# # Packing the second layer's first bias into one 33-row rank-2 matmul, and adding filler matmuls before and early in the node loop to keep TensorE clocked up

A Trainium2 kernel in raw Bass, reviewed for correctness before it was run.

## The reference

~~~python
import numpy as np
import jax
import jax.numpy as jnp
def _softmax(x, axis=-1):
    return jax.nn.softmax(x, axis=axis)
def _gelu(x):
    return jax.nn.gelu(x, approximate=True)
def _silu(x):
    return jax.nn.silu(x)
def _sigmoid(x):
    return jax.nn.sigmoid(x)
def _layernorm(x, axis=-1, eps=1e-05):
    m = jnp.mean(x, axis=axis, keepdims=True)
    v = jnp.var(x, axis=axis, keepdims=True)
    return (x - m) / jnp.sqrt(v + eps)
def _scatter_add(tgt, idx, src, axis=0):
    return tgt.at[idx].add(src)
def _segment_sum(src, seg, n):
    return jax.ops.segment_sum(src, seg, n)
kernel_name = 'mk_gnn_resnorm_d2_gnn_r8_e12472'
def setup_inputs(seed: int=0):
    np.random.seed(seed)
    _w = jnp.asarray
    def _rec_inputs():
        import jax
        import jax.numpy as jnp
        _gk = jax.random.key(seed)
        x = -0.0002117 + 1 * jax.random.normal(jax.random.fold_in(_gk, 1), (1250, 512), jnp.float32)
        _s = jax.random.randint(jax.random.fold_in(_gk, 2), (10000,), 0, 1250, jnp.int32)
        _d = jax.random.randint(jax.random.fold_in(_gk, 3), (10000,), 0, 1250, jnp.int32)
        _loop = jnp.arange(1250, dtype=jnp.int32)
        src = jnp.concatenate([_s, _d, _loop])
        dst = jnp.concatenate([_d, _s, _loop])
        _o = jnp.argsort(dst, stable=True)
        src = src[_o]
        dst = dst[_o]
        return (x, src, dst)
    x, src, dst = _rec_inputs()
    def _L0_gnn_setup():
        import jax, jax.numpy as jnp
        import numpy as np
        BN_EPS = 1e-05
        def batch_norm(h, gamma, beta):
            mu = jnp.mean(h, axis=0)
            var = jnp.var(h, axis=0)
            return (h - mu) * jax.lax.rsqrt(var + BN_EPS) * gamma + beta
        key = jax.random.key(seed)
        ks = jax.random.split(key, 6)
        N, E, dim = (6250, 200000, 512)
        hidden = dim * 2
        x = jax.random.normal(ks[0], (N, dim), dtype=jnp.float32)
        edge_index = jax.random.randint(ks[1], (2, E), 0, N, dtype=jnp.int64)
        s1 = 1.0 / np.sqrt(dim)
        s2 = 1.0 / np.sqrt(hidden)
        return {'x': x, 'edge_index': edge_index, 'eps': jnp.float32(0.0), 'W1': jax.random.uniform(ks[2], (dim, hidden), jnp.float32, -s1, s1), 'b1': jnp.zeros((hidden,), jnp.float32), 'g1': jnp.ones((hidden,), jnp.float32), 'be1': jnp.zeros((hidden,), jnp.float32), 'W2': jax.random.uniform(ks[3], (hidden, dim), jnp.float32, -s2, s2), 'b2': jnp.zeros((dim,), jnp.float32), 'g2': jnp.ones((dim,), jnp.float32), 'be2': jnp.zeros((dim,), jnp.float32)}
    _L0_gnn_all = _L0_gnn_setup()
    _L0_gnn_in = {k: v for k, v in _L0_gnn_all.items() if k in ('eps', 'W1', 'b1', 'g1', 'be1', 'W2', 'b2', 'g2', 'be2')}
    del _L0_gnn_all
    def _L1_gnn_setup():
        import jax, jax.numpy as jnp
        import numpy as np
        N = 6250
        E = 50000
        D_IN = 512
        D_HID = 256
        D_OUT = 512
        key = jax.random.key(seed)
        k1, k2, k3, k4 = jax.random.split(key, 4)
        x = jax.random.normal(k1, (N, D_IN), dtype=jnp.float32)
        edge_index = jax.random.randint(k2, (2, E), 0, N, dtype=jnp.int64)
        W1 = jax.random.normal(k3, (D_IN, D_HID), dtype=jnp.float32) * (1.0 / np.sqrt(D_IN))
        b1 = jnp.zeros((D_HID,), dtype=jnp.float32)
        W2 = jax.random.normal(k4, (D_HID, D_OUT), dtype=jnp.float32) * (1.0 / np.sqrt(D_HID))
        b2 = jnp.zeros((D_OUT,), dtype=jnp.float32)
        return {'x': x, 'edge_index': edge_index, 'W1': W1, 'b1': b1, 'W2': W2, 'b2': b2}
    _L1_gnn_all = _L1_gnn_setup()
    _L1_gnn_in = {k: v for k, v in _L1_gnn_all.items() if k in ('W1', 'b1', 'W2', 'b2')}
    del _L1_gnn_all
    return {'x': x, 'src': src, 'dst': dst, 'L0_gnn_eps': _L0_gnn_in['eps'], 'L0_gnn_W1': _L0_gnn_in['W1'], 'L0_gnn_b1': _L0_gnn_in['b1'], 'L0_gnn_g1': _L0_gnn_in['g1'], 'L0_gnn_be1': _L0_gnn_in['be1'], 'L0_gnn_W2': _L0_gnn_in['W2'], 'L0_gnn_b2': _L0_gnn_in['b2'], 'L0_gnn_g2': _L0_gnn_in['g2'], 'L0_gnn_be2': _L0_gnn_in['be2'], 'L1_gnn_W1': _L1_gnn_in['W1'], 'L1_gnn_b1': _L1_gnn_in['b1'], 'L1_gnn_W2': _L1_gnn_in['W2'], 'L1_gnn_b2': _L1_gnn_in['b2']}
def reference(x, src, dst, L0_gnn_eps, L0_gnn_W1, L0_gnn_b1, L0_gnn_g1, L0_gnn_be1, L0_gnn_W2, L0_gnn_b2, L0_gnn_g2, L0_gnn_be2, L1_gnn_W1, L1_gnn_b1, L1_gnn_W2, L1_gnn_b2):
    import jax
    import jax.numpy as jnp
    def _L0_gnn_ref(x, edge_index, eps, W1, b1, g1, be1, W2, b2, g2, be2):
        import jax, jax.numpy as jnp
        import numpy as np
        BN_EPS = 1e-05
        def batch_norm(h, gamma, beta):
            mu = jnp.mean(h, axis=0)
            var = jnp.var(h, axis=0)
            return (h - mu) * jax.lax.rsqrt(var + BN_EPS) * gamma + beta
        N = x.shape[0]
        src, dst = (edge_index[0], edge_index[1])
        agg = jax.ops.segment_sum(x[src], dst, num_segments=N)
        h = (1.0 + eps) * x + agg
        h = jax.nn.relu(batch_norm(h @ W1 + b1, g1, be1))
        h = h @ W2 + b2
        h = jax.nn.relu(batch_norm(h, g2, be2))
        return x + h
    def _L1_gnn_ref(x, edge_index, W1, b1, W2, b2):
        import jax, jax.numpy as jnp
        import numpy as np
        N = 6250
        E = 50000
        D_IN = 512
        D_HID = 256
        D_OUT = 512
        h = jax.nn.relu(x @ W1 + b1) @ W2 + b2
        row, col = (edge_index[0], edge_index[1])
        agg = jax.ops.segment_sum(h[col], row, num_segments=h.shape[0])
        return h + agg
    edge_index = jnp.stack([src, dst])
    x = _layernorm(x + _L0_gnn_ref(x, edge_index, L0_gnn_eps, L0_gnn_W1, L0_gnn_b1, L0_gnn_g1, L0_gnn_be1, L0_gnn_W2, L0_gnn_b2, L0_gnn_g2, L0_gnn_be2), axis=-1)
    x = _layernorm(x + _L1_gnn_ref(x, edge_index, L1_gnn_W1, L1_gnn_b1, L1_gnn_W2, L1_gnn_b2), axis=-1)
    return x
_drawn_inputs = setup_inputs
def setup_inputs(seed=0):
    import zlib
    import numpy as np
    out = dict(_drawn_inputs(seed))
    spreads = {'L0_gnn_b1': (0.0, 0.8),
     'L0_gnn_g1': (1.0, 0.2),
     'L0_gnn_be1': (0.0, 0.622),
     'L0_gnn_b2': (0.0, 0.8),
     'L0_gnn_g2': (1.0, 0.2),
     'L0_gnn_be2': (0.0, 0.1),
     'L1_gnn_b1': (0.0, 0.1),
     'L1_gnn_b2': (0.0, 0.1)}
    factors = {}
    for name, (base, spread) in spreads.items():
        noise = np.random.default_rng([zlib.crc32(name.encode()), seed]).standard_normal(out[name].shape)
        drawn = base * np.exp(spread * noise) if base else spread * noise
        out[name] = jnp.asarray(drawn.astype(out[name].dtype))
    for name, factor in factors.items():
        out[name] = (out[name] * factor).astype(out[name].dtype)
    return out
~~~

## The kernel before

This version passed the check below.

Parts that the change does not touch are left out, as marked.

~~~python
from contextlib import ExitStack
import concourse.bass as bass
from concourse import mybir
from concourse.alu_op_type import AluOpType as ALU
F32 = mybir.dt.float32
F32R = mybir.dt.float32r
BF16 = mybir.dt.bfloat16
I32 = mybir.dt.int32
ACT = mybir.ActivationFunctionType
AX_X = mybir.AxisListType.X
P = 128
EPS = 1e-5
BANK = 512
def cdiv(a, b):
    return -(-a // b)
def gnn_kernel(nc, x, src, dst, eps, w1, b1, g1, be1, w2, b2, g2, be2, lw1, lb1, lw2, lb2, out, a_spill):
    N, D = x.shape
    (E,) = src.shape
    H = w1.shape[1]
    L = lw1.shape[1]
    NT = cdiv(N, P)
    rows = [min(P, N - P * k) for k in range(NT)]
    DT, HT, LT = D // P, H // P, L // P
    WIN = 10
    NW = N // WIN
    RUN = 2 * P
    WG = 5
    NG = NW // WG
    KEYS = NT * WIN
    GCOLS = WG * KEYS
    ER = NW
    EC = E // ER
    assert N % WIN == 0 and NW % WG == 0 and E % ER == 0 and GCOLS <= BANK and NW <= P
    CH = [(0, 250), (250, 750), (750, 1250)]
    CHG = [5, 15, 25]
    assert CH[-1][1] == N and all(g * WG * WIN == c[1] for g, c in zip(CHG, CH))
    last_order = [1, 2, 0]
    BT = HT + DT
    BIG = 4096.0
    ctx = ExitStack()
    with ctx:
        def sem(name):
            return ctx.enter_context(nc.semaphore(name))
        base = cdiv(nc.sbuf_base, 64) * 64
        KB = 1024
# ... lines 46 to 48 left out
        R_W = R_W1S + DT * H * 4
        assert R_W >= R_H0 + 2 * DT * N * 4
        R_HOT = R_W + 32 * KB
        R_MISC = R_HOT + 2 * cdiv(N * 4, 64) * 64
# ... lines 53 to 67 left out
        AT = at("AT", [P, NT, N], F32R, R_AT)
        h0h = [at(f"h0h{c}", [P, DT, c1 - c0], F32R, R_H0 + 2 * DT * c0 * 4) for c, (c0, c1) in enumerate(CH)]
        h0l = [at(f"h0l{c}", [P, DT, c1 - c0], F32R, R_H0 + DT * (c0 + c1) * 4) for c, (c0, c1) in enumerate(CH)]
        wh = at("wh", [P, HT, DT * P], F32R, R_W)
        wl = at("wl", [P, HT, DT * P], F32R, R_W + 16 * KB)
        hot_s = [at(f"hot_s{i}", [P, WG, P, 2], BF16, R_HOT + i * 4608) for i in range(2)]
# ... lines 74 to 84 left out
        A = [at("A0", [P, 8, N], F32R, R_X2), at("A1", [P, NT - 8, N], F32R, R_AT)]
# ... lines 86 to 94 left out
        TMP = [R_W]
# ... lines 96 to 118 left out
        lo_i = tmp("lo_i", [P, RUN], I32)
        lo_f = tmp("lo_f", [P, RUN], F32)
        key0 = tmp("key0", [P, RUN], F32)
        key = tmp("key", [P, RUN], F32)
        n_out = tmp("n_out", [P, 1], F32)
        par_r = tmp("par_r", [P, P], F32)
        ident = misc("ident", [P, P], F32)
        iota2 = misc("iota2", [P, P, 2], BF16)
        keyT = misc("keyT", [P, NW, 2], BF16)
        loT = misc("loT", [P, NW, 2], BF16)
        win_col = misc("win_col", [P, 1], F32)
        ones = misc("ones", [P, 1], F32)
        one_r = misc("one_r", [1, P], F32R)
        flag = misc("flag", [1, 1], I32)
        eps_in = misc("eps_in", [P, 1], F32)
        asked = misc("asked", [1, 1], F32)
        eps1 = misc("eps1", [P, 1], F32)
        diag = misc("diag", [P, P], F32)
        epsc = misc("epsc", [P, 1], F32)
        par = misc("par", [P, 3 * BT], F32)
        lb1r = misc("lb1r", [1, L], F32)
        lb1h = misc("lb1h", [1, L], F32R)
        lb1l = misc("lb1l", [1, L], F32R)
        b2_all = misc("b2_all", [P, D], F32)
        deg1 = misc("deg1", [P, NT], F32)
        stats = misc("stats", [P, 18], F32)
        mv = misc("mv", [P, 2], F32)
        std = misc("std", [P, 1], F32)
        rstd = misc("rstd", [P, 1], F32)
        col = misc("col", [P, 4], F32)
        ln_s = misc("ln_s", [P, NT, 6], F32)
        ln_mv = misc("ln_mv", [P, NT, 2], F32)
        ln_m = misc("ln_m", [P, NT, 2], F32)
        ln_q = misc("ln_q", [P, NT], F32)
        ln_std = misc("ln_std", [P, NT], F32)
# ... lines 154 to 156 left out
        xtl = at("xtl", [P, 2, D], F32R, R_H0 + DT * N * 4 + 4 * KB)
        stage = [at(f"stage{i}", [P, BANK], F32, R_X + (16 + 2 * i) * KB) for i in range(2)]
        stage += [u32[:, :, :].rearrange("p a b -> p (a b)")]
        stage += [misc(f"stage{i}", [P, BANK], F32) for i in range(3, 5)]
        assert cursor[0] <= nc.sbuf_usable_end, (cursor[0], nc.sbuf_usable_end)
        ps = ctx.enter_context(nc.psum_tensor("ps", [P, 8, BANK], F32))
        dst_in, prev_in, src_in, eps_in_s, par_in, lb1_in, b2_in = (
            sem(n) for n in ("dst_in", "prev_in", "src_in", "eps_in_s", "par_in", "lb1_in", "b2_in"))
        x_in, x_in2, w1_in, w2_in, lw_in, x_again = (sem(n) for n in ("x_in", "x_in2", "w1_in", "w2_in", "lw_in", "x_again"))
        stored = sem("stored")
        spilled = [sem(f"spilled{i}") for i in range(len(stage))]
        A_in = [sem(f"A_in{i}") for i in range(cdiv(NT, 2))]
        runs_asked = sem("runs_asked")
        prev_set, const, ident_set = sem("prev_set"), sem("const"), sem("ident_set")
        dve = sem("dve")
        pool = sem("pool")
        rowsel, rowed, start_set, run_d_in, run_s_in = (
            sem(n) for n in ("rowsel", "rowed", "start_set", "run_d_in", "run_s_in"))
        keys_set, keys_T, counted, flag_set, par_T, par_set, diag_set = (
            sem(n) for n in ("keys_set", "keys_T", "counted", "flag_set", "par_T", "par_set", "diag_set"))
        xh_set, xl_set, w1h_set, w1l_set = (sem(n) for n in ("xh_set", "xl_set", "w1h_set", "w1l_set"))
        hot, built, AT_set = sem("hot"), sem("built"), sem("AT_set")
        gen_hot, gen_used, gen_sum, gen_copied = (
            sem(n) for n in ("gen_hot", "gen_used", "gen_sum", "gen_copied"))
        h0_sum, h0h_set, h0l_set = sem("h0_sum"), sem("h0h_set"), sem("h0l_set")
        z_sum, z_part, var_set, std_set, aff_set, act_set = (
            sem(n) for n in ("z_sum", "z_part", "var_set", "std_set", "aff_set", "act_set"))
        a1h_set, a1l_set, a1l_last, w2h_set, w2l_set, deg_set = (
            sem(n) for n in ("a1h_set", "a1l_set", "a1l_last", "w2h_set", "w2l_set", "deg_set"))
        lwh_set, lwl_set = sem("lwh_set"), sem("lwl_set")
        h2_T, ln_var, ln_std_s, ln_aff, x1_set, x1_T, xth_set, xtl_set = (
            sem(n) for n in ("h2_T", "ln_var", "ln_std_s", "ln_aff", "x1_set", "x1_T", "xth_set", "xtl_set"))
        u_sum, u32_set, uh_set, ul_set = (sem(n) for n in ("u_sum", "u32_set", "uh_set", "ul_set"))
        late_T, late_set = sem("late_T"), sem("late_set")
        loops_set, A_T, A_act, A_dve, a1_first_used = (
            sem(n) for n in ("loops_set", "A_T", "A_act", "A_dve", "a1_first_used"))
        v_sum, vh_set, vl_set, base_set = sem("v_sum"), sem("vh_set"), sem("vl_set"), sem("base_set")
        y_sum, ln2_mean, ln2_var, ln2_std, ln2_aff, out_even, out_odd = (
            sem(n) for n in ("y_sum", "ln2_mean", "ln2_var", "ln2_std", "ln2_aff", "out_even", "out_odd"))
        full = P * (N // P)
        half = NT // 2
        RING = 6
# ... lines 199 to 204 left out
        AQ = N // BANK
        LATE = AQ * BANK // P
        W_LATE = N - P * LATE
        NJ = NT * AQ
        JT = 4
        assert NJ // JT == HT // 2 + 1 and NJ % JT == 0 and NJ % len(stage) == 0 and LATE == HT and NT % 2 == 0
        VB = cdiv(LT * N, BANK)
# ... lines 212 to 232 left out
        NI = len(CH) * DT
# ... lines 234 to 240 left out
        tail_units = units[(len(CH) - 1) * per:]
        items_after = [[i for i, k in lot if k == NT - 1] for lot in slot_units]
        block = ctx.enter_context(nc.Block())
        @block.sync
        def _(sp):
            sp.dma_start(dst_i[0:ER, :], dst.rearrange("(p f) -> p f", p=ER)).then_inc(dst_in, 16)
            sp.wait_ge(prev_set, 1)
            with nc.allow_non_contiguous_dma("one column of the edge rows"):
                sp.dma_start(prev_i[1:ER, :], dst.rearrange("(p f) -> p f", p=ER)[0:ER - 1, EC - 1:EC]
                             ).then_inc(prev_in, 16)
            sp.dma_start(xs[:, 0:half, :], x[0:half * P, :].rearrange("(t p) d -> p t d", p=P)).then_inc(x_in, 16)
            sp.dma_start(src_i[0:ER, :], src.rearrange("(p f) -> p f", p=ER)).then_inc(src_in, 16)
            sp.dma_start(lb1r[:, :], lb1.rearrange("(o d) -> o d", o=1)).then_inc(lb1_in, 16)
            sp.wait_ge(runs_asked, 1)
            sp.dma_start(xs[:, half:NT - 1, :], x[half * P:full, :].rearrange("(t p) d -> p t d", p=P)
                         ).then_inc(x_in2, 16)
            sp.dma_start(xs[0:rows[-1], NT - 1, :], x[full:N, :]).then_inc(x_in2, 16)
            sp.dma_start(w1s[:, :, :], w1.rearrange("(k p) n -> p k n", p=P)).then_inc(w1_in, 16)
            sp.dma_start(b2_all[:, :], lb2.rearrange("(o d) -> o d", o=1).broadcast_to([P, D])).then_inc(b2_in, 16)
            sp.wait_ge(h0_sum, NI)
            sp.dma_start(w2s[:, :, :], w2.rearrange("(k p) n -> p k n", p=P)).then_inc(w2_in, 16)
            for j in range(NJ):
                sp.wait_ge((A_act, A_dve)[j % 2], j // 2 + 1)
                kd = j // AQ
                c0, c1 = part_cols(j)
# ... lines 266 to 290 left out
            sp.wait_ge(src_in, 16)
        @block.gpsimd
        def _(pl):
            n = [0]
            def link(ins):
                n[0] += 1
                ins.then_inc(pool, 1)
                pl.wait_ge(pool, n[0])
            nc.gpsimd.memset(prev_i[:, :], -1).then_inc(prev_set, 1)
            nc.gpsimd.iota(win_row[:, :], pattern=[[WIN, NW]], base=0, channel_multiplier=0,
                           allow_small_or_imprecise_dtypes=True).then_inc(const, 1)
            nc.gpsimd.iota(win_col[:, :], pattern=[[0, 1]], base=0, channel_multiplier=WIN,
                           allow_small_or_imprecise_dtypes=True).then_inc(const, 1)
            nc.gpsimd.memset(dst_f[:, EC:EC + 1], float(EC)).then_inc(const, 1)
            nc.gpsimd.memset(ones[:, :], 1.0).then_inc(const, 1)
            nc.gpsimd.iota(iota2[:, :, :], pattern=[[1, P], [0, 2]], base=0, channel_multiplier=0,
                           allow_small_or_imprecise_dtypes=True).then_inc(const, 1)
            link(nc.gpsimd.memset(ident[:, :], 0.0))
            nc.gpsimd.affine_select(out=ident[:, :], in_=ident[:, :], compare_op=ALU.not_equal, fill=1.0,
                                    base=0, pattern=[[-1, P]], channel_multiplier=1).then_inc(ident_set, 1)
            nc.gpsimd.memset(epsc[:, :], EPS).then_inc(const, 1)
            nc.gpsimd.memset(one_r[:, :].bitcast(F32), 1.0).then_inc(const, 1)
            pl.wait_ge(start_set, 1)
            nc.gpsimd.indirect_dma_start(run_d[0:NW, :], None, dst.rearrange("(e o) -> e o", o=1),
                                         bass.IndirectOffsetOnAxis(ap=start_i[0:NW, :], axis=0)).then_inc(run_d_in, 16)
            nc.gpsimd.indirect_dma_start(run_s[0:NW, :], None, src.rearrange("(e o) -> e o", o=1),
                                         bass.IndirectOffsetOnAxis(ap=start_i[0:NW, :], axis=0)).then_inc(run_s_in, 16)
            nc.gpsimd.memset(asked[:, :], 0.0).then_inc(runs_asked, 1)
            for k in range(NT):
                pl.wait_ge(xh_set, k + 1)
                nc.gpsimd.tensor_tensor(xl[0:rows[k], k, :], xs[0:rows[k], k, :],
                                        xh[0:rows[k], k, :].bitcast(F32), ALU.subtract).then_inc(xl_set, 1)
            nc.gpsimd.iota(nodes[:, :], pattern=[[1, N]], base=0, channel_multiplier=0,
                           allow_small_or_imprecise_dtypes=True).then_inc(const, 1)
            nc.gpsimd.memset(gen_0[:, :], 0.0).then_inc(const, 1)
            for d in range(DT):
                pl.wait_ge(w1h_set, d + 1)
                nc.gpsimd.tensor_tensor(wl[:, :, d * P:d * P + P], w1s[:, d, :].rearrange("p (m c) -> p m c", c=P),
                                        wh[:, :, d * P:d * P + P].bitcast(F32), ALU.subtract).then_inc(w1l_set, 1)
            pl.wait_ge(h0_sum, NI)
            for k in range(NT):
                own = AT[0:rows[k], k, P * k:P * k + rows[k]]
                nc.gpsimd.tensor_tensor(own, own.bitcast(F32), ident[0:rows[k], 0:rows[k]], ALU.add
                                        ).then_inc(loops_set, 1)
            for t in range(HT):
                pl.wait_ge(w2h_set, t + 1)
                nc.gpsimd.tensor_tensor(wl[:, t, :], w2s[:, t, :], wh[:, t, :].bitcast(F32),
                                        ALU.subtract).then_inc(w2l_set, 1)
                if t < HT - 1:
                    pl.wait_ge(a1h_set, t + 1)
                    nc.gpsimd.tensor_tensor(a1(a1l, t), a32[t % 2][:, :], a1(a1h, t).bitcast(F32),
                                            ALU.subtract).then_inc(a1l_set, 1)
            pl.wait_ge(lwh_set, 3)
            nc.gpsimd.tensor_tensor(lw1l[:, :, :], lws[:, :, :], lw1h[:, :, :].bitcast(F32),
                                    ALU.subtract).then_inc(lwl_set, 1)
            nc.gpsimd.tensor_tensor(lw2l[:, :, :], lw2s[:, :, :], lw2h[:, :, :].bitcast(F32),
                                    ALU.subtract).then_inc(lwl_set, 1)
            nc.gpsimd.tensor_tensor(lb1l[:, :], lb1r[:, :], lb1h[:, :].bitcast(F32),
                                    ALU.subtract).then_inc(lwl_set, 1)
            def u_low(k):
                pl.wait_ge(uh_set, k + 1)
                nc.gpsimd.tensor_tensor(ul[0:rows[k], k, :], u32[0:rows[k], k % 2, :],
                                        uh[0:rows[k], k, :].bitcast(F32), ALU.subtract).then_inc(ul_set, 1)
            for k in range(NT):
                u_low(k)
            for k in range(0, NT, 2):
                pl.wait_ge(ln2_aff, k + 1)
                r = rows[k]
                nc.gpsimd.tensor_scalar(xs[0:r, k, :], xs[0:r, k, :], ln_r[0:r, k, 0:1], ln_r[0:r, k, 1:2],
                                        ALU.mult, ALU.add).then_inc(out_even, 1)
        @block.scalar
        def _(act):
# ... lines 363 to 366 left out
            def x_high(k):
                if k == 0:
                    act.wait_ge(x_in, 16)
                if k == half:
                    act.wait_ge(x_in2, 32)
                nc.scalar.activation(xh[0:rows[k], k, :], xs[0:rows[k], k, :], ACT.Copy).then_inc(xh_set, 1)
            def group_out(g):
                act.wait_ge(built, g + 1)
                nc.scalar.activation(
                    AT[:, :, g * WG * WIN:(g + 1) * WG * WIN].rearrange("p k (w d) -> p k w d", w=WG),
                    ps[:, g % 2, 0:GCOLS].rearrange("p (w k d) -> p k w d", w=WG, k=NT), ACT.Copy
                ).then_inc(AT_set, 1)
            def w1_high(d):
                if d == 0:
                    act.wait_ge(w1_in, 16)
                nc.scalar.activation(wh[:, :, d * P:d * P + P], w1s[:, d, :].rearrange("p (m c) -> p m c", c=P),
                                     ACT.Copy).then_inc(w1h_set, 1)
            def h0_high(i):
                c, d = divmod(i, DT)
                c0, c1 = CH[c]
                act.wait_ge(h0_sum, i + 1)
                if i == 0:
                    act.wait_ge(const, 9)
                if i == NI - DT:
                    act.wait_ge(w1l_set, DT)
                nc.scalar.activation(h0h[c][:, d, :], ps[:, 2 + i % 6, 0:c1 - c0], ACT.Copy).then_inc(h0h_set, 1)
            for k in range(NT - 3):
                x_high(k)
            act.wait_ge(flag_set, 1)
            bad = act.value_load(flag[0:1, 0:1], min_val=0, max_val=1)
            with act.If(bad == 0):
                for g in range(NG):
                    group_out(g)
                    if g < 3:
                        x_high(NT - 3 + g)
# ... lines 402 to 431 left out
            def w2_high(t):
                act.wait_ge(z_sum, t + 1)
                if t == 0:
                    act.wait_ge(w2_in, 16)
                nc.scalar.activation(wh[:, t, :], w2s[:, t, :], ACT.Copy).then_inc(w2h_set, 1)
            def A_out(j):
                act.wait_ge(A_T, j + 1)
                if j >= len(stage):
                    act.wait_ge(spilled[j % len(stage)], 16 * (j // len(stage)))
                o, i = part_out(j)
                nc.scalar.activation(o, i, ACT.Copy).then_inc(A_act, 1)
            for j in range(0, JT, 2):
                A_out(j)
            for t in range(HT):
# ... lines 446 to 448 left out
                    A_out(more[0])
                if t == 0:
                    act.wait_ge(h0_sum, NI)
                if t == HT // 2:
                    act.wait_ge(A_T, NJ)
                    act.wait_ge(deg_set, NT)
                act.wait_ge(act_set, 2 * t + 2)
                nc.scalar.activation(a1(a1h, t), a32[t % 2][:, :], ACT.Copy).then_inc(a1h_set, 1)
                w2_high(t)
                for j in more[1:]:
                    A_out(j)
            act.wait_ge(lw_in, 32)
            act.wait_ge(lb1_in, 16)
            act.wait_ge(a1l_set, HT - 1)
            act.wait_ge(a1l_last, 1)
            nc.scalar.activation(lw1h[:, :, :], lws[:, :, :], ACT.Copy).then_inc(lwh_set, 1)
            nc.scalar.activation(lw2h[:, :, :], lw2s[:, :, :], ACT.Copy).then_inc(lwh_set, 1)
            nc.scalar.activation(lb1h[:, :], lb1r[:, :], ACT.Copy).then_inc(lwh_set, 1)
            for t in range(HT, BT):
                affine(t)
            def late_out(i):
                act.wait_ge(late_T, i + 1)
                k = 2 * i
                o = ps[:, 2 + i, 0:2 * W_LATE].rearrange("p (t c) -> p t c", t=2)
                if rows[k + 1] == P:
                    nc.scalar.activation(A[0][:, k:k + 2, P * LATE:N], o, ACT.Copy).then_inc(late_set, 2)
                else:
                    for t in range(2):
                        r = rows[k + t]
                        nc.scalar.activation(a_rows(k + t)[0:r, P * LATE:N], o[0:r, t, :], ACT.Copy).then_inc(late_set, 1)
            def ln_root(k):
                act.wait_ge(ln_var, k + 1)
# ... lines 481 to 488 left out
            def xt_high(k):
                r = rows[k]
                act.wait_ge(x1_T, k + 1)
                if k == 0:
                    act.wait_ge(lwl_set, 3)
                if k >= 2:
                    act.wait_ge(u_sum, k - 1)
                nc.scalar.activation(xth[:, k % 2, :].rearrange("p (d c) -> p d c", c=P)[:, :, 0:r],
                                     ps[:, 1, :].rearrange("p (d c) -> p d c", c=P)[:, :, 0:r],
                                     ACT.Copy).then_inc(xth_set, 1)
            def u_relu(k):
                r = rows[k]
# ... lines 501 to 504 left out
                act.wait_ge(u32_set, k + 1)
                nc.scalar.activation(uh[0:r, k, :], u32[0:r, k % 2, :], ACT.Copy).then_inc(uh_set, 1)
            for i in range(3):
                late_out(i)
# ... lines 509 to 519 left out
            for i, b in enumerate(v_order):
                act.wait_ge(v_sum, i + 1)
                if i == 0:
                    act.wait_ge(u_sum, NT)
                f = slice(b * BANK, b * BANK + v_width[b])
                nc.scalar.activation(vh[:, f], ps[:, V0 + b, 0:v_width[b]], ACT.Copy).then_inc(vh_set, 1)
            sq = [u32[:, :, :].rearrange("p a b -> p (a b)"), lw1h[:, 0:2, :].rearrange("p a b -> p (a b)")]
            def ln2_root(k):
# ... lines 528 to 548 left out
        def _(v):
            n = [0]
            def link(ins):
                n[0] += 1
                ins.then_inc(dve, 1)
                v.wait_ge(dve, n[0])
            v.wait_ge(dst_in, 16)
            v.wait_ge(const, 3)
            link(nc.vector.tensor_copy(dst_f[0:ER, 0:EC], dst_i[0:ER, :]))
            v.wait_ge(prev_in, 16)
            link(nc.vector.tensor_copy(prev_f[0:ER, :], prev_i[0:ER, :]))
            link(nc.vector.tensor_scalar(after[0:ER, :], win_row[0:ER, :], prev_f[0:ER, 0:1], None, ALU.is_gt))
            link(nc.vector.tensor_scalar(below[0:ER, :], win_row[0:ER, :], dst_f[0:ER, EC - 1:EC], None, ALU.is_gt))
            nc.vector.tensor_tensor(edge_row[0:ER, :], after[0:ER, :], below[0:ER, :],
                                    ALU.subtract).then_inc(rowsel, 1)
            v.wait_ge(rowed, 1)
            link(nc.vector.tensor_scalar(less[0:NW, :], ps[0:NW, 0, 0:EC], win_col[0:NW, 0:1], 0.0, ALU.is_lt,
                                         ALU.add, accum_out=lo_n[0:NW, 0:1]))
            link(nc.vector.tensor_tensor(lo_n[0:NW, 1:2], lo_n[0:NW, 0:1], ps[0:NW, 0, EC:EC + 1], ALU.add))
            link(nc.vector.tensor_scalar(lo_n[0:NW, 2:3], lo_n[0:NW, 1:2], float(E - RUN), 0.0, ALU.min, ALU.max))
            nc.vector.tensor_copy(start_i[0:NW, :], lo_n[0:NW, 2:3]).then_inc(start_set, 1)
            v.wait_ge(eps_in_s, 16)
            v.wait_ge(ident_set, 1)
            link(nc.vector.tensor_scalar(eps1[:, :], eps_in[:, :], 1.0, None, ALU.add))
            nc.vector.tensor_scalar(diag[:, :], ident[:, :], eps1[:, 0:1], None, ALU.mult).then_inc(diag_set, 1)
            v.wait_ge(run_d_in, 16)
            link(nc.vector.tensor_scalar(off[0:NW, :], run_d[0:NW, :], win_col[0:NW, 0:1], None, ALU.subtract))
            nc.vector.tensor_scalar(over[0:NW, :], off[0:NW, :], float(WIN), BIG, ALU.is_ge, ALU.mult).then_inc(dve, 1)
            n[0] += 1
            link(nc.vector.tensor_scalar(under[0:NW, :], off[0:NW, :], 0.0, BIG, ALU.is_lt, ALU.mult))
            link(nc.vector.tensor_tensor_reduce(out=outside[0:NW, :], in0=over[0:NW, :], in1=under[0:NW, :], scale=1.0,
                                                scalar=0.0, op0=ALU.add, op1=ALU.add, accum_out=n_out[0:NW, :]))
            link(nc.vector.tensor_tensor(key0[0:NW, :], off[0:NW, :], outside[0:NW, :], ALU.add))
            v.wait_ge(run_s_in, 16)
            nc.vector.tensor_scalar(hi_i[0:NW, :], run_s[0:NW, :], 7, None, ALU.logical_shift_right).then_inc(dve, 1)
# ... lines 584 to 593 left out
            q = ps[:, 0, 0:4 * NW].rearrange("p (a c w) -> p a w c", a=2, c=2)
            link(nc.vector.tensor_copy(keyT[:, :, :], q[:, 0]))
            link(nc.vector.tensor_copy(loT[:, :, :], q[:, 1]))
            v.wait_ge(counted, 1)
            nc.vector.tensor_scalar(flag[0:1, :], ps[0:1, 1, 0:1], BIG * (NW * RUN - E), None,
                                    ALU.not_equal).then_inc(flag_set, 1)
            def one_hots(g):
                if g >= 2:
                    v.wait_ge(built, g - 1)
                w = slice(g * WG, (g + 1) * WG)
                nc.vector.tensor_tensor(
                    hot_s[g % 2][:, :, :, :], iota2[:, None, :, :].broadcast_to([P, WG, P, 2]),
# ... lines 606 to 615 left out
            EARLY = 2
# ... lines 617 to 620 left out
            with v.If(bad == 0):
                late = []
                for g in range(NG):
                    if g >= EARLY:
                        one_hots(g)
                    while late and late[0][0] <= g:
                        h0_low(late.pop(0)[1])
                    late += [(g + 2, i) for i in items_after[g]]
                for _, i in late:
                    h0_low(i)
            with v.Else():
                v.wait_ge(src_in, 16)
                v.wait_ge(const, 9)
                nc.vector.tensor_copy(gen_src[0:ER, :], src_i[0:ER, :]).then_inc(gen_copied, 1)
                with v.Fori(0, NT) as h:
                    with v.Fori(0, EC) as f:
                        v.wait_ge(gen_copied, h * 4 + 1)
                        v.wait_ge(gen_used, h * (EC + 1) + f + 1)
                        nc.vector.tensor_scalar(gen_s[0:ER, :], iota2[0:ER, :, 0], gen_src[0:ER, bass.ds(f, 1)],
                                                None, ALU.is_equal).then_inc(gen_hot, 1)
                        nc.vector.tensor_scalar(gen_d[0:ER, :], nodes[0:ER, :], dst_f[0:ER, bass.ds(f, 1)],
                                                None, ALU.is_equal).then_inc(gen_hot, 1)
                    v.wait_ge(gen_sum, h + 1)
                    for c, (c0, c1) in enumerate(CH):
                        nc.vector.tensor_copy(AT[:, bass.ds(h, 1), c0:c1],
# ... lines 646 to 654 left out
            def batch_norm(t):
# ... lines 656 to 662 left out
                for n_c, c in enumerate(last_order if t == BT - 1 else range(len(CH))):
                    c0, c1 = CH[c]
                    if t == BT - 1:
                        v.wait_ge(z_part, n_c + 1)
                    link(nc.vector.bn_stats(stats[:, 6 * c:6 * c + 6], ps[:, zbank(t, c), 0:c1 - c0]))
                nc.vector.bn_aggr(mv[:, :], stats[:, :]).then_inc(var_set, 1)
                v.wait_ge(var_set, t + 1)
                link(nc.vector.tensor_tensor(col[:, 0:1], mv[:, 0:1], b, ALU.add))
                link(nc.vector.tensor_tensor(col[:, 1:2], b, col[:, 0:1], ALU.subtract))
                v.wait_ge(std_set, t + 1)
                link(nc.vector.reciprocal(rstd[:, :], std[:, :]))
                if t >= 1:
                    v.wait_ge(act_set, 2 * t)
                link(nc.vector.tensor_tensor(col[:, 2:3], rstd[:, :], g, ALU.mult))
                nc.vector.scalar_tensor_tensor(out=col[:, 3:4], in0=col[:, 1:2], scalar=col[:, 2:3], in1=be,
                                               op0=ALU.mult, op1=ALU.add).then_inc(aff_set, 1)
# ... lines 679 to 700 left out
            def ln_stats(k):
                r = rows[k]
                v.wait_ge(h2_T, k + 1)
                link(nc.vector.scalar_tensor_tensor(out=xs[0:r, k, :], in0=xs[0:r, k, :], scalar=2.0,
                                                    in1=ps[0:r, 0, :], op0=ALU.mult, op1=ALU.add))
                link(nc.vector.bn_stats(ln_s[0:r, k, :], xs[0:r, k, :]))
                nc.vector.bn_aggr(ln_mv[0:r, k, :], ln_s[0:r, k, :]).then_inc(ln_var, 1)
            def ln_scale(k, root, done):
                r = rows[k]
                v.wait_ge(root, k + 1)
                link(nc.vector.reciprocal(ln_r[0:r, k, 0:1], ln_std[0:r, k:k + 1]))
                nc.vector.scalar_tensor_tensor(out=ln_r[0:r, k, 1:2], in0=ln_mv[0:r, k, 0:1], scalar=-1.0,
                                               in1=ln_r[0:r, k, 0:1], op0=ALU.mult, op1=ALU.mult).then_inc(done, 1)
# ... lines 714 to 736 left out
            for i, b in enumerate(v_order):
                v.wait_ge(vh_set, i + 1)
                f = slice(b * BANK, b * BANK + v_width[b])
                nc.vector.tensor_tensor(vl[:, f], ps[:, V0 + b, 0:v_width[b]], vh[:, f].bitcast(F32),
                                        ALU.subtract).then_inc(vl_set, 1)
# ... lines 742 to 762 left out
        def _(pe):
            mm = nc.tensor.matmul
            pe.wait_ge(rowsel, 1)
            mm(ps[0:NW, 0, 0:EC], edge_row[0:ER, :], dst_f[0:ER, 0:EC], start=True, stop=True)
            mm(ps[0:NW, 0, EC:EC + 1], below[0:ER, :], dst_f[0:ER, EC:EC + 1], start=True, stop=True).then_inc(rowed, 1)
            def own(i, k0=0, k1=NT):
                c, d = divmod(i, DT)
# ... lines 770 to 788 left out
            last.then_inc(keys_T, 1)
            pe.wait_ge(const, 5)
            pe.wait_ge(par_set, 1)
            mm(ps[0:1, 1, 0:1], n_out[0:NW, :], ones[0:NW, :], start=True, stop=True).then_inc(counted, 1)
            own(DT, 0, half)
            def build(g):
# ... lines 795 to 869 left out
            for t in range(HT):
                if t >= 2:
                    pe.wait_ge(act_set, 2 * t - 2)
                for c, (c0, c1) in enumerate(CH):
                    if t == 0:
                        pe.wait_ge(h0l_set, max(DT * (c + 1), 7 + c))
                    for d in range(DT):
                        for j, (w, h) in enumerate(((wh, h0h), (wl, h0h), (wh, h0l))):
                            last = mm(ps[:, zbank(t, c), 0:c1 - c0], w[:, t, d * P:d * P + P], h[c][:, d, :],
                                      start=(d == 0 and j == 0), stop=(d == DT - 1 and j == 2))
                        if c == len(CH) - 1 and d == DT - 1:
# ... lines 881 to 888 left out
            def hidden2(t, k, j, c):
                w, a = ((wh, a1h), (wl, a1h), (wh, a1l))[j]
                c0, c1 = CH[c]
                return mm(ps[:, zbank(t, c), 0:c1 - c0], w[:, k, (t - HT) * P:(t - HT + 1) * P], a1(a, k)[:, c0:c1],
                          start=(k == 0 and j == 0), stop=(k == HT - 1 and j == 2))
            for t, k0, k1 in runs:
# ... lines 895 to 943 left out
                                               ident[0:r, 0:r])
                last.then_inc(x1_T, 1)
            def hidden(k):
                r = rows[k]
                pe.wait_ge(xtl_set, k + 1)
                if k == 0:
                    pe.wait_ge(lwl_set, 3)
                if k == 0:
                    pe.wait_ge(late_set, 2)
                if k >= 1:
                    pe.wait_ge(u32_set, k)
                o = ps[0:r, 2, 0:L]
                mm(o, one_r[:, 0:r], lb1h[:, :], start=True, stop=False)
                mm(o, one_r[:, 0:r], lb1l[:, :], start=False, stop=False)
                for d in range(DT):
                    for j, (xt, w) in enumerate(((xth, lw1h), (xtl, lw1h), (xth, lw1l))):
                        last = mm(o, xt[:, k % 2, d * P:d * P + r], w[:, d, :], start=False,
                                  stop=(d == DT - 1 and j == 2))
                last.then_inc(u_sum, 1)
            def own_and_neighbours(k):
                r = rows[k]
                pe.wait_ge(ul_set, k + 1)
                if k == 0:
                    pe.wait_ge(late_set, NT)
                pe.wait_ge(A_in[k // 2], 16 if rows[k - k % 2 + 1] == P else 32)
                def product(m, j, b, c0, c1):
                    f = m * N - b * BANK
                    return mm(ps[:, V0 + b, f + c0:f + c1], (uh, ul)[j][0:r, k, m * P:m * P + P], a_rows(k)[0:r, c0:c1],
                              start=(k == 0 and j == 0 and v_first[b] == m), stop=(k == NT - 1 and j == 1),
                              skip_group_check=True)
                if k < NT - 1:
                    for m in range(LT):
                        for j in range(2):
                            for mb, b, c0, c1 in v_blocks:
                                if mb == m:
                                    product(m, j, b, c0, c1)
                    return
                for bank in v_order:
                    for m, b, c0, c1 in v_blocks:
                        if b == bank:
                            for j in range(2):
                                last = product(m, j, b, c0, c1)
                    last.then_inc(v_sum, 1)
            pe.wait_ge(act_set, 2 * BT - 2)
            for i in range(3):
                late_rows(i)
            for s in range(-1, NT + 3):
                if s == 1:
                    for i in range(3, NT // 2):
                        late_rows(i)
                if 0 <= s - 1 < NT:
                    x1_cols(s - 1)
                if 0 <= s - 2 < NT:
                    hidden(s - 2)
                if s + 1 < NT:
                    h2_rows(s + 1)
                if s >= 3:
                    own_and_neighbours(s - 3)
            for k in range(NT):
                r = rows[k]
                pe.wait_ge(vl_set, v_needed(k))
                if k >= V0:
                    pe.wait_ge(ln2_mean, k - V0 + 1)
                for m in range(LT):
                    f = m * N + P * k
                    for j, (part, w) in enumerate(((vh, lw2h), (vl, lw2h), (vh, lw2l))):
                        last = mm(ps[0:r, k % V0, :], part[:, f:f + r], w[:, m, :],
                                  start=(m == 0 and j == 0), stop=(m == LT - 1 and j == 2))
                last.then_inc(y_sum, 1)
_INS = ["x", "src", "dst", "L0_gnn_eps", "L0_gnn_W1", "L0_gnn_b1", "L0_gnn_g1", "L0_gnn_be1", "L0_gnn_W2",
        "L0_gnn_b2", "L0_gnn_g2", "L0_gnn_be2", "L1_gnn_W1", "L1_gnn_b1", "L1_gnn_W2", "L1_gnn_b2"]
def kernel(**inputs):
    import numpy as np
    import concourse.bacc as bacc
    from concourse.bass_utils import run_bass_kernel_spmd
    nc = bacc.Bacc("TRN2", target_bir_lowering=False, num_devices=1)
    arrays, args = {}, []
    for name in _INS:
        a = np.ascontiguousarray(inputs[name]).reshape(np.shape(inputs[name]) or (1,))
        arrays[f"in_{name}"] = a
        args.append(nc.dram_tensor(f"in_{name}", a.shape, mybir.dt.from_np(a.dtype), kind="ExternalInput").ap())
    n, d = inputs["x"].shape
    args.append(nc.dram_tensor("out_0", (n, d), F32, kind="ExternalOutput").ap())
    args.append(nc.dram_tensor("a_spill", (n, n // BANK * BANK), F32, kind="Internal").ap())
# ... lines 1028 to 1031 left out
~~~

## The change

The bias `lb1` is split into a rounded part and a remainder, and the old code added them with two one-row matmuls per node tile. The new code keeps the rounded part on partition 0 and the remainder on partition 32 of one tile `lb1p`, with zeros between them, and `one_r` has ones on the same two partitions, so one matmul per tile adds both. It also issues `keep_warm` matmuls on a free PSUM bank, using weights still in `wh`, so that the PE array does not fall back to its slow clock while the layer-norm chain starts.

~~~diff
--- before.py
+++ after.py
@@ -127,19 +127,18 @@
         keyT = misc("keyT", [P, NW, 2], BF16)
         loT = misc("loT", [P, NW, 2], BF16)
         win_col = misc("win_col", [P, 1], F32)
         ones = misc("ones", [P, 1], F32)
-        one_r = misc("one_r", [1, P], F32R)
+        one_r = misc("one_r", [33, P], F32R)
         flag = misc("flag", [1, 1], I32)
         eps_in = misc("eps_in", [P, 1], F32)
         asked = misc("asked", [1, 1], F32)
         eps1 = misc("eps1", [P, 1], F32)
         diag = misc("diag", [P, P], F32)
         epsc = misc("epsc", [P, 1], F32)
         par = misc("par", [P, 3 * BT], F32)
-        lb1r = misc("lb1r", [1, L], F32)
-        lb1h = misc("lb1h", [1, L], F32R)
-        lb1l = misc("lb1l", [1, L], F32R)
+        lb1r = misc("lb1r", [33, L], F32)
+        lb1p = misc("lb1p", [33, L], F32R)
         b2_all = misc("b2_all", [P, D], F32)
         deg1 = misc("deg1", [P, NT], F32)
         stats = misc("stats", [P, 18], F32)
         mv = misc("mv", [P, 2], F32)
@@ -165,9 +164,9 @@
         x_in, x_in2, w1_in, w2_in, lw_in, x_again = (sem(n) for n in ("x_in", "x_in2", "w1_in", "w2_in", "lw_in", "x_again"))
         stored = sem("stored")
         spilled = [sem(f"spilled{i}") for i in range(len(stage))]
         A_in = [sem(f"A_in{i}") for i in range(cdiv(NT, 2))]
-        runs_asked = sem("runs_asked")
+        runs_asked, lb1_zero = sem("runs_asked"), sem("lb1_zero")
         prev_set, const, ident_set = sem("prev_set"), sem("const"), sem("ident_set")
         dve = sem("dve")
         pool = sem("pool")
         rowsel, rowed, start_set, run_d_in, run_s_in = (
@@ -249,9 +248,11 @@
                 sp.dma_start(prev_i[1:ER, :], dst.rearrange("(p f) -> p f", p=ER)[0:ER - 1, EC - 1:EC]
                              ).then_inc(prev_in, 16)
             sp.dma_start(xs[:, 0:half, :], x[0:half * P, :].rearrange("(t p) d -> p t d", p=P)).then_inc(x_in, 16)
             sp.dma_start(src_i[0:ER, :], src.rearrange("(p f) -> p f", p=ER)).then_inc(src_in, 16)
-            sp.dma_start(lb1r[:, :], lb1.rearrange("(o d) -> o d", o=1)).then_inc(lb1_in, 16)
+            sp.wait_ge(lb1_zero, 1)
+            for row in (0, 32):
+                sp.dma_start(lb1r[row:row + 1, :], lb1.rearrange("(o d) -> o d", o=1)).then_inc(lb1_in, 16)
             sp.wait_ge(runs_asked, 1)
             sp.dma_start(xs[:, half:NT - 1, :], x[half * P:full, :].rearrange("(t p) d -> p t d", p=P)
                          ).then_inc(x_in2, 16)
             sp.dma_start(xs[0:rows[-1], NT - 1, :], x[full:N, :]).then_inc(x_in2, 16)
@@ -308,9 +309,12 @@
             link(nc.gpsimd.memset(ident[:, :], 0.0))
             nc.gpsimd.affine_select(out=ident[:, :], in_=ident[:, :], compare_op=ALU.not_equal, fill=1.0,
                                     base=0, pattern=[[-1, P]], channel_multiplier=1).then_inc(ident_set, 1)
             nc.gpsimd.memset(epsc[:, :], EPS).then_inc(const, 1)
-            nc.gpsimd.memset(one_r[:, :].bitcast(F32), 1.0).then_inc(const, 1)
+            nc.gpsimd.memset(lb1r[:, :], 0.0).then_inc(lb1_zero, 1)
+            link(nc.gpsimd.memset(one_r[:, :].bitcast(F32), 0.0))
+            link(nc.gpsimd.memset(one_r[0:1, :].bitcast(F32), 1.0))
+            link(nc.gpsimd.memset(one_r[32:33, :].bitcast(F32), 1.0))
             pl.wait_ge(start_set, 1)
             nc.gpsimd.indirect_dma_start(run_d[0:NW, :], None, dst.rearrange("(e o) -> e o", o=1),
                                          bass.IndirectOffsetOnAxis(ap=start_i[0:NW, :], axis=0)).then_inc(run_d_in, 16)
             nc.gpsimd.indirect_dma_start(run_s[0:NW, :], None, src.rearrange("(e o) -> e o", o=1),
@@ -344,10 +348,13 @@
             nc.gpsimd.tensor_tensor(lw1l[:, :, :], lws[:, :, :], lw1h[:, :, :].bitcast(F32),
                                     ALU.subtract).then_inc(lwl_set, 1)
             nc.gpsimd.tensor_tensor(lw2l[:, :, :], lw2s[:, :, :], lw2h[:, :, :].bitcast(F32),
                                     ALU.subtract).then_inc(lwl_set, 1)
-            nc.gpsimd.tensor_tensor(lb1l[:, :], lb1r[:, :], lb1h[:, :].bitcast(F32),
+            low = slice(32, 33)
+            pl.wait_ge(lwl_set, 2)
+            nc.gpsimd.tensor_tensor(lb1p[low, :], lb1r[low, :], lb1p[low, :].bitcast(F32),
                                     ALU.subtract).then_inc(lwl_set, 1)
+            pl.wait_ge(lwl_set, 3)
             def u_low(k):
                 pl.wait_ge(uh_set, k + 1)
                 nc.gpsimd.tensor_tensor(ul[0:rows[k], k, :], u32[0:rows[k], k % 2, :],
                                         uh[0:rows[k], k, :].bitcast(F32), ALU.subtract).then_inc(ul_set, 1)
@@ -385,9 +392,9 @@
                 c, d = divmod(i, DT)
                 c0, c1 = CH[c]
                 act.wait_ge(h0_sum, i + 1)
                 if i == 0:
-                    act.wait_ge(const, 9)
+                    act.wait_ge(const, 8)
                 if i == NI - DT:
                     act.wait_ge(w1l_set, DT)
                 nc.scalar.activation(h0h[c][:, d, :], ps[:, 2 + i % 6, 0:c1 - c0], ACT.Copy).then_inc(h0h_set, 1)
             for k in range(NT - 3):
@@ -457,14 +464,14 @@
                 w2_high(t)
                 for j in more[1:]:
                     A_out(j)
             act.wait_ge(lw_in, 32)
-            act.wait_ge(lb1_in, 16)
+            act.wait_ge(lb1_in, 32)
             act.wait_ge(a1l_set, HT - 1)
             act.wait_ge(a1l_last, 1)
             nc.scalar.activation(lw1h[:, :, :], lws[:, :, :], ACT.Copy).then_inc(lwh_set, 1)
             nc.scalar.activation(lw2h[:, :, :], lw2s[:, :, :], ACT.Copy).then_inc(lwh_set, 1)
-            nc.scalar.activation(lb1h[:, :], lb1r[:, :], ACT.Copy).then_inc(lwh_set, 1)
+            nc.scalar.activation(lb1p[:, :], lb1r[:, :], ACT.Copy).then_inc(lwh_set, 1)
             for t in range(HT, BT):
                 affine(t)
             def late_out(i):
                 act.wait_ge(late_T, i + 1)
@@ -629,9 +636,9 @@
                 for _, i in late:
                     h0_low(i)
             with v.Else():
                 v.wait_ge(src_in, 16)
-                v.wait_ge(const, 9)
+                v.wait_ge(const, 8)
                 nc.vector.tensor_copy(gen_src[0:ER, :], src_i[0:ER, :]).then_inc(gen_copied, 1)
                 with v.Fori(0, NT) as h:
                     with v.Fori(0, EC) as f:
                         v.wait_ge(gen_copied, h * 4 + 1)
@@ -952,10 +959,9 @@
                     pe.wait_ge(late_set, 2)
                 if k >= 1:
                     pe.wait_ge(u32_set, k)
                 o = ps[0:r, 2, 0:L]
-                mm(o, one_r[:, 0:r], lb1h[:, :], start=True, stop=False)
-                mm(o, one_r[:, 0:r], lb1l[:, :], start=False, stop=False)
+                mm(o, one_r[:, 0:r], lb1p[:, :], start=True, stop=False)
                 for d in range(DT):
                     for j, (xt, w) in enumerate(((xth, lw1h), (xtl, lw1h), (xth, lw1l))):
                         last = mm(o, xt[:, k % 2, d * P:d * P + r], w[:, d, :], start=False,
                                   stop=(d == DT - 1 and j == 2))
@@ -986,12 +992,17 @@
                     last.then_inc(v_sum, 1)
             pe.wait_ge(act_set, 2 * BT - 2)
             for i in range(3):
                 late_rows(i)
+            def keep_warm(n):
+                for _ in range(n):
+                    mm(ps[:, 1, :], wh[:, 0, 0:P], wh[:, 0, :], start=True, stop=True)
+            keep_warm(6)
             for s in range(-1, NT + 3):
                 if s == 1:
                     for i in range(3, NT // 2):
                         late_rows(i)
+                    keep_warm(9)
                 if 0 <= s - 1 < NT:
                     x1_cols(s - 1)
                 if 0 <= s - 2 < NT:
                     hidden(s - 2)
~~~

## The check

The check is the build for the chip, then a run in the instruction-level simulator with its race detector on. The run must end, and the outputs must be finite and agree with the reference within bounds. The ways it can end:

A. it passes
B. a data race: two accesses to the same memory (SBUF, PSUM or DRAM) that nothing orders, a PSUM bank conflict among them
C. a semaphore race: a wait that different increments can meet, or an increment or clear that is not ordered with a wait and can change what the wait sees
D. deadlock or hang: instructions wait on each other for ever, whether the build finds the cycle, the simulator stops, or the run times out
E. NaN or inf turns up in an output or on the way
F. wrong values: finite, but they differ from the reference by more than the check allows
G. a read of memory that was never written or still holds another tile's data, or an access out of bounds
H. the build refuses the kernel: no space, an operand or instruction that the hardware rules do not allow, or a check of the builder such as low-precision accumulation
I. the chip stops the program with an error

## The review, before the run

**`lb1r`.** Pool's `memset(lb1r[:, :], 0.0)` increments `lb1_zero`, and SP waits for it before the two row DMAs, so the overlapping writes are ordered. Each DMA adds 16 to `lb1_in`. ScalarE now waits for 32, which needs both. Rows 1–31 are zero before ScalarE copies all 33, so nothing unwritten is read. The new SP wait cannot form a cycle: Pool reaches that memset before its first foreign wait, `start_set`.

**`lb1p`.** ScalarE writes all 33 rows as the third `lwh_set` increment, and Pool has already passed `pl.wait_ge(lwh_set, 3)`. Pool then rewrites row 32 in place as `lb1r - lb1p`. The AT diagonal update is an existing in-place op of the same kind. All operands start at partition 32, a quadrant start. Pool raises `lwl_set` to 3 in order, its own waits for 2 and 3 follow their increments, and PE waits for 3 before `hidden(0)`.

**`one_r`.** Three linked memsets (zero, row 0, row 32) bring `pool` from 1 to 4, and each is awaited before the next. PE is ordered behind them through the later `const` increments, ScalarE's wait and `h0h_set`, and again through `lwl_set`.

**`const` recount.** The increments are now win_row 1, win_col 2, dst_f 3, ones 4, iota2 5, epsc 6, nodes 7, gen_0 8. The two waits for 9 became 8, still the last increment. The waits for 3 and 5 keep their meaning. A wait for 9 hidden in an omitted part would hang; none is visible.

**The bias matmul.** K is 33 for both operands, and N is 256. Rows 1–31 contribute 0·0, row 0 the rounded part and row 32 the remainder, the same sum as before. It keeps `start=True`, and the following products keep `start=False`. Both fp32r operands are produced as before: `one_r` through a bitcast memset, `lb1p` by fp32r writes.

**`keep_warm`, bank 1.** The output is 128×512 fp32, exactly one bank, as the Trainium skill's PSUM page requires. The next user of bank 1 is `x1_cols`, which first writes at `s == 1`, after `keep_warm(9)` in PE order. `xt_high(0)` reads only after `x1_T`.

The remaining question is earlier readers of bank 1. The waits for z are consistent with z on banks 2–4 and 5–7 by parity: `max(DT * (c + 1), 7 + c)` frees bank 2+c. The low banks served the A transposes. ScalarE and VectorE evacuate those in the first half of the `HT` loop, before their work for `t = 10`. `pe.wait_ge(act_set, 2 * BT - 2)` therefore follows them by program order plus `aff_set`. Tile 11 may still be in flight, but on banks 5–7.

**`keep_warm`, `wh`.** Slice 0 holds finite rounded W2 values that PE already used. The danger is a later tile reusing `R_W`, for example `uh`, since its address is not shown. Its first write comes after the result of `hidden(0)` at `s == 2`, behind both bursts in PE order. `xth` and `xtl` sit in the R_H0 region and A sits at R_X2 and R_AT. LN work before `s == 1` uses xs and small tiles.

**Accumulation state.** Each filler opens and closes its own group, and no group is open in bank 1. The transposes already overwrite older contents on every tile.

**Space.** Per partition, `one_r` is unchanged and one 1 KiB bias tile disappears. One semaphore is added to about a hundred.

The least trusted place is `keep_warm`, because the addresses around `R_W` and the last use of bank 1 are in omitted lines. The visible waits are consistent with both being free.

Chances: A 87%, B 5%, C 1%, D 2%, E 1%, F 1%, G 1%, H 2%, I 0%.

Forecast: A

## The result

The version passed the check.

## An earlier try

An earlier version of this change failed with a data race:

~~~text
RaceCondition: Serialization hazard (Pool instruction with Q7 core 0 writing SBUF partitions 32-47 then Pool instruction with Q7 core 2 writing SBUF partitions 32-47): the earlier instruction is Pool instruction #18 and engine Pool is only synchronized with Pool instructions through #17 when the current instruction issues; two Q7 cores both reading, or both writing, the same 16 SBUF partitions at the same time can corrupt data and hang the Pool engine (seen on trn2 hardware). Make the Pool engine wait for the earlier instruction's completion before it issues the current one.
Earlier instruction:
I-271 :  PL Memset wait:S[pool]>=3 out=[dt.float32@one_r_122_set+4096:[[128, 1], [1, 128]]] mode=Const constant=1065353216  update:S[const]++1
Current instruction:
I-281 :  PL TensorTensor wait:S[xh_set]>=1 out=[dt.float32r@xl_53_set:[[5120, 128], [1, 512]]] in=[dt.float32@xs_49_set:[[5120, 128], [1, 512]], dt.float32@xh_52_set:[[5120, 128], [1, 512]]] op=AluOpType.subtract  update:S[xl_set]++1
~~~

From that version to this one:

~~~diff
--- before.py
+++ after.py
@@ -307,19 +307,19 @@
             nc.gpsimd.iota(iota2[:, :, :], pattern=[[1, P], [0, 2]], base=0, channel_multiplier=0,
                            allow_small_or_imprecise_dtypes=True).then_inc(const, 1)
             link(nc.gpsimd.memset(ident[:, :], 0.0))
             nc.gpsimd.affine_select(out=ident[:, :], in_=ident[:, :], compare_op=ALU.not_equal, fill=1.0,
                                     base=0, pattern=[[-1, P]], channel_multiplier=1).then_inc(ident_set, 1)
             nc.gpsimd.memset(epsc[:, :], EPS).then_inc(const, 1)
             nc.gpsimd.memset(lb1r[:, :], 0.0).then_inc(lb1_zero, 1)
             link(nc.gpsimd.memset(one_r[:, :].bitcast(F32), 0.0))
             link(nc.gpsimd.memset(one_r[0:1, :].bitcast(F32), 1.0))
-            nc.gpsimd.memset(one_r[32:33, :].bitcast(F32), 1.0).then_inc(const, 1)
+            link(nc.gpsimd.memset(one_r[32:33, :].bitcast(F32), 1.0))
             pl.wait_ge(start_set, 1)
             nc.gpsimd.indirect_dma_start(run_d[0:NW, :], None, dst.rearrange("(e o) -> e o", o=1),
                                          bass.IndirectOffsetOnAxis(ap=start_i[0:NW, :], axis=0)).then_inc(run_d_in, 16)
             nc.gpsimd.indirect_dma_start(run_s[0:NW, :], None, src.rearrange("(e o) -> e o", o=1),
                                          bass.IndirectOffsetOnAxis(ap=start_i[0:NW, :], axis=0)).then_inc(run_s_in, 16)
             nc.gpsimd.memset(asked[:, :], 0.0).then_inc(runs_asked, 1)
             for k in range(NT):
                 pl.wait_ge(xh_set, k + 1)
                 nc.gpsimd.tensor_tensor(xl[0:rows[k], k, :], xs[0:rows[k], k, :],
@@ -344,20 +344,22 @@
                     pl.wait_ge(a1h_set, t + 1)
                     nc.gpsimd.tensor_tensor(a1(a1l, t), a32[t % 2][:, :], a1(a1h, t).bitcast(F32),
                                             ALU.subtract).then_inc(a1l_set, 1)
             pl.wait_ge(lwh_set, 3)
             nc.gpsimd.tensor_tensor(lw1l[:, :, :], lws[:, :, :], lw1h[:, :, :].bitcast(F32),
                                     ALU.subtract).then_inc(lwl_set, 1)
             nc.gpsimd.tensor_tensor(lw2l[:, :, :], lw2s[:, :, :], lw2h[:, :, :].bitcast(F32),
                                     ALU.subtract).then_inc(lwl_set, 1)
             low = slice(32, 33)
+            pl.wait_ge(lwl_set, 2)
             nc.gpsimd.tensor_tensor(lb1p[low, :], lb1r[low, :], lb1p[low, :].bitcast(F32),
                                     ALU.subtract).then_inc(lwl_set, 1)
+            pl.wait_ge(lwl_set, 3)
             def u_low(k):
                 pl.wait_ge(uh_set, k + 1)
                 nc.gpsimd.tensor_tensor(ul[0:rows[k], k, :], u32[0:rows[k], k % 2, :],
                                         uh[0:rows[k], k, :].bitcast(F32), ALU.subtract).then_inc(ul_set, 1)
             for k in range(NT):
                 u_low(k)
             for k in range(0, NT, 2):
                 pl.wait_ge(ln2_aff, k + 1)
                 r = rows[k]
@@ -385,19 +387,19 @@
                 if d == 0:
                     act.wait_ge(w1_in, 16)
                 nc.scalar.activation(wh[:, :, d * P:d * P + P], w1s[:, d, :].rearrange("p (m c) -> p m c", c=P),
                                      ACT.Copy).then_inc(w1h_set, 1)
             def h0_high(i):
                 c, d = divmod(i, DT)
                 c0, c1 = CH[c]
                 act.wait_ge(h0_sum, i + 1)
                 if i == 0:
-                    act.wait_ge(const, 9)
+                    act.wait_ge(const, 8)
                 if i == NI - DT:
                     act.wait_ge(w1l_set, DT)
                 nc.scalar.activation(h0h[c][:, d, :], ps[:, 2 + i % 6, 0:c1 - c0], ACT.Copy).then_inc(h0h_set, 1)
             for k in range(NT - 3):
                 x_high(k)
             act.wait_ge(flag_set, 1)
             bad = act.value_load(flag[0:1, 0:1], min_val=0, max_val=1)
             with act.If(bad == 0):
                 for g in range(NG):
@@ -629,19 +631,19 @@
                     if g >= EARLY:
                         one_hots(g)
                     while late and late[0][0] <= g:
                         h0_low(late.pop(0)[1])
                     late += [(g + 2, i) for i in items_after[g]]
                 for _, i in late:
                     h0_low(i)
             with v.Else():
                 v.wait_ge(src_in, 16)
-                v.wait_ge(const, 9)
+                v.wait_ge(const, 8)
                 nc.vector.tensor_copy(gen_src[0:ER, :], src_i[0:ER, :]).then_inc(gen_copied, 1)
                 with v.Fori(0, NT) as h:
                     with v.Fori(0, EC) as f:
                         v.wait_ge(gen_copied, h * 4 + 1)
                         v.wait_ge(gen_used, h * (EC + 1) + f + 1)
                         nc.vector.tensor_scalar(gen_s[0:ER, :], iota2[0:ER, :, 0], gen_src[0:ER, bass.ds(f, 1)],
                                                 None, ALU.is_equal).then_inc(gen_hot, 1)
                         nc.vector.tensor_scalar(gen_d[0:ER, :], nodes[0:ER, :], dst_f[0:ER, bass.ds(f, 1)],
                                                 None, ALU.is_equal).then_inc(gen_hot, 1)
~~~

## Why

**Pool instructions at partition 32.** This is the place the earlier try decides. There `nc.gpsimd.memset(one_r[32:33, :].bitcast(F32), 1.0)` only incremented `const`, and Pool did not wait for it. The detector named that memset and a later `xl` subtract. The two tiles share no bytes.

The hazard is the cores. By the tool text, Q7 core 0 writes partitions 32-47 for the one-row memset, while core 2 writes them for the 128-row subtract. The GPSIMD page of the Trainium skill says consecutive Pool instructions are no barrier between the cores. The old one-row tiles started at partition 0; the new layout moves Pool work to partition 32.

In the passing version all three `one_r` memsets go through `link`. After the `ident` memset they take `pool` to 2, 3 and 4. The wait for 3 stands before the row-32 memset, as the tool text shows, and the wait for 4 stands after it.

**The remainder row.** `lb1p[low, :]` is again a Pool operation on partition 32 alone. `pl.wait_ge(lwl_set, 2)` makes the `lw1l` and `lw2l` subtracts finish first. In the lines shown, only these two and the `lb1p` subtract after the wait raise `lwl_set`, so 2 means both.

`pl.wait_ge(lwl_set, 3)` then holds back `u_low`. That second wait may be redundant. `u_low(0)` waits for `uh_set`, which follows `hidden(0)`, and that already waits for `lwl_set` 3. No run left out either wait alone, so the need for each is not settled.

**The `const` count.** Linking the last `one_r` memset removes one increment. The sum is now two iotas, `dst_f`, `ones`, `iota2`, `epsc`, `nodes` and `gen_0`, which is 8. Both waits moved from 9 to 8. Had one stayed at 9, ScalarE in `h0_high` or VectorE in the `Else` branch would wait for ever (not run).

**The bias input.** `sp.wait_ge(lb1_zero, 1)` puts the zero memset of `lb1r` before both row DMAs. Without it, the memset and the DMAs would write the same rows unordered (not run). `act.wait_ge(lb1_in, 32)` counts both DMAs. Rows 1 to 31 are zero in both `lb1r` and `one_r`. Unwritten rows would hold NaN in the simulator, and a zero on the other side would not cancel it.

**The arithmetic.** ScalarE copies all 33 rows of `lb1r`, which puts the rounded bias in rows 0 and 32 and zeros between them, and Pool replaces row 32 by the remainder. The matmul sums row 0 and row 32, which is what the two old matmuls did. It keeps `start=True`, and the products after it keep `start=False`.

**The filler matmuls.** They write bank 1 with `start=True`, and read `wh` slice 0. `keep_warm(9)` stands before `x1_cols(0)` at `s == 1`, so that call's transposes overwrite the filler output. After `x1_cols(0)` it would have destroyed the columns that `xt_high(0)` reads, or raced with that read (not run). Earlier users of bank 1 and later tiles over `wh` are partly in omitted lines. The pass with the race detector on shows no conflict there, but not which line provides the order.

## On a chip

The simulator pass does not show that the 6 and 9 fillers hold the PE array at full clock: the Trainium skill's TensorE page describes a free-running activity window, and no timing is shown. The tool text says that the kind of two-core overlap the waits guard against can corrupt data and hang the Pool engine, as seen on trn2 hardware; whether this version runs clean on a chip is not shown.

## The review in hindsight

The forecast was right, and the `const` recount, the `lb1_zero` order and the place of the fillers before `x1_cols` all hold.

The step nearest the real danger was thin. "Three linked memsets (zero, row 0, row 32) bring `pool` from 1 to 4, and each is awaited before the next" treats the waits as order among writes to `one_r`. The wait after the last memset matters against `xl`, a different tile. Likewise "its own waits for 2 and 3 follow their increments" tests only for a hang, and "All operands start at partition 32, a quadrant start" tests only alignment.

The review never asked which Q7 core serves a one-row Pool instruction at partition 32, so it did not say why those waits are there. The earlier try failed on exactly that. The `[32:33]` slice next to the 128-row subtracts was the place to ask.

## What to carry to other kernels

When a change moves a Pool operand to start at a partition other than 0, check the Pool instructions before and after it, not just the adjacent ones and even on unrelated tiles: different Q7 cores may serve the same 16 partitions, and program order does not separate them. Put a completion wait on Pool between the shifted instruction and each such instruction that nothing else orders. When an increment moves from one semaphore to another for this, recount every wait on the one it left.
